# A change to a kernel

A Trainium2 kernel in raw Bass. Each change is traced through the code before it is run; then its result is given, and at the end why.

## The inputs

The reference program's inputs, by name, type and shape:

~~~text
x: float32 [8, 256, 256]
ctx_1024: float32 [8, 256, 256]
g_xattn: float32 [1]
g_ffn: float32 [1]
L0_xattn_Wq: float32 [256, 256]
L0_xattn_Wk: float32 [256, 256]
L0_xattn_Wv: float32 [256, 256]
L0_ffn_Wg: float32 [8, 256]
L0_ffn_W1: float32 [8, 512, 256]
L0_ffn_b1: float32 [8, 512]
L0_ffn_A1: float32 [8, 16, 256]
L0_ffn_B1: float32 [8, 512, 16]
L0_ffn_W2: float32 [8, 256, 512]
L0_ffn_b2: float32 [8, 256]
L0_ffn_A2: float32 [8, 16, 512]
L0_ffn_B2: float32 [8, 256, 16]
L0_ffn_W3: float32 [8, 512, 256]
L0_ffn_b3: float32 [8, 512]
L0_ffn_A3: float32 [8, 16, 256]
L0_ffn_B3: float32 [8, 512, 16]
~~~

## The kernel

This version passes the check below. Parts that the changes do not touch are left out, as marked.

~~~python
from contextlib import ExitStack
import numpy as np
import concourse.bass as bass
from concourse import mybir
F32 = mybir.dt.float32
F32R = mybir.dt.float32r
BF16 = mybir.dt.bfloat16
I32 = mybir.dt.int32
U32 = mybir.dt.uint32
ALU = mybir.AluOpType
ACT = mybir.ActivationFunctionType
AX = mybir.AxisListType.X
P = 128
B, S, D = 8, 256, 256
E, HID, R, K = 8, 512, 16, 2
TOK = B * S
NJ = TOK // P
CH = D // P
HC = HID // P
TPB = S // P
NT_SLOTS = TOK * K // P + E - 1
XBUF = 4
KJ = K * NJ
EPS = 1e-5
GAMMA = 0.96875
KINDS = 3
WCOL = CH * HID
UNITS = 2 * KINDS
UC = WCOL // 2
LCOL = D + HID
LROWS = 3 * R
NSTAGE = 4
BROWS = 3 * 32
BCOL = 2 * HID + D
C_TRI, C_IOTA, C_SEG = 0, P, 2 * P
C_HI = 3 * P
C_TILE = C_HI + KJ
C_E = C_TILE + NT_SLOTS
C_P = C_E + E
C_PAD = C_P + 1
C_END = C_PAD + 1
def flamingo(nc, x, ctxT, wqkv, tables, mask, gates_in, w_all, lora, biases, wgT, ident_in, consts, out):
    xn2_d = nc.dram_tensor("xn2_rows", (TOK, D), F32, kind="Internal").ap()
    x2_d = nc.dram_tensor("x2_rows", (TOK, D), F32, kind="Internal").ap()
    lora_d = nc.dram_tensor("lora_parts", (E, LROWS, KINDS * LCOL), F32, kind="Internal").ap()
    y_d = nc.dram_tensor("y_rows", (K * TOK, D), F32, kind="Internal").ap()
    whole = ExitStack()
    with whole:
        def sb(stack, name, shape, dt=F32):
            return stack.enter_context(nc.sbuf_tensor(name, shape, dt))
        def sem(name):
            return whole.enter_context(nc.semaphore(name))
        bank = [whole.enter_context(nc.psum_tensor(f"bank{i}", [P, 512], F32)) for i in range(8)]
        WH = sb(whole, "WH", [P, E * KINDS * WCOL], F32R)
        WL = sb(whole, "WL", [P, E * KINDS * WCOL], BF16)
        ident = sb(whole, "ident", [P, P])
        cst = sb(whole, "cst", [P, C_END])
        tg = sb(whole, "tg", [P, 2])
        M2 = sb(whole, "M2", [P, NJ, K])
# ... lines 60 to 67 left out
        x2 = [sb(early, f"x2_{p}", [P, TPB, D]) for p in range(2)]
# ... lines 69 to 71 left out
        xn2 = [sb(early, f"xn2_{p}", [P, TPB, D]) for p in range(2)]
# ... lines 73 to 80 left out
        LS = [sb(early, f"LS{i}", [LROWS, LCOL], F32R) for i in range(2)]
# ... lines 82 to 84 left out
        rs1 = sb(early, "rs1", [P, TPB]); nm1 = sb(early, "nm1", [P, TPB])
        st2 = sb(early, "st2", [P, TPB, 6]); mv2 = sb(early, "mv2", [P, TPB, 2])
        rs2 = sb(early, "rs2", [P, TPB]); nm2 = sb(early, "nm2", [P, TPB])
        L8 = sb(early, "L8", [P, TPB, E])
        M8 = sb(early, "M8", [P, TPB, 8])
        I8 = sb(early, "I8", [P, TPB, 8], U32)
        early.close()
        SEL = sb(whole, "SEL", [BROWS, E, P], BF16)
        B3 = sb(whole, "B3", [BROWS, BCOL], BF16)
        X2 = sb(whole, "X2", [P, NJ, D])
        gate = sb(whole, "gate", [P, K, NJ])
        gidx = sb(whole, "gidx", [P, NT_SLOTS], U32)
        sidx = sb(whole, "sidx", [P, NT_SLOTS], U32)
        eid = sb(whole, "eid", [1, NT_SLOTS], I32)
        route = ExitStack()
        braw = sb(route, "braw", [BROWS, BCOL]); bmid = sb(route, "bmid", [BROWS, BCOL], BF16)
        bhi = sb(route, "bhi", [BROWS, BCOL], BF16)
        tri = sb(route, "tri", [P, P], BF16); ones = sb(route, "ones", [P, P], BF16)
        idxf = sb(route, "idxf", [P, K, NJ])
        OH = sb(route, "OH", [P, K, E, NJ], BF16); H = sb(route, "H", [P, E, NJ], BF16)
        CNT = sb(route, "CNT", [P, E, NJ]); INC = sb(route, "INC", [P, E, NJ])
        ti = sb(route, "ti", [P, E], I32); ts = sb(route, "ts", [P, E], I32)
        nt = sb(route, "nt", [P, E]); tend = sb(route, "tend", [P, E]); base = sb(route, "base", [P, E])
        one8 = sb(route, "one8", [P, E])
        Z = sb(route, "Z", [P, E, NJ]); PO = sb(route, "PO", [P, E, NJ])
        PK = sb(route, "PK", [P, K, E, NJ]); pos = sb(route, "pos", [P, K, NJ])
# ... lines 111 to 113 left out
        AT = sb(route, "AT", [P, KJ, 3, NT_SLOTS], BF16)
        BS = sb(route, "BS", [P, KJ, P], BF16)
        SV = sb(route, "SV", [P, 3, NT_SLOTS]); val = sb(route, "val", [P, NT_SLOTS])
        gof = sb(route, "gof", [P, NT_SLOTS]); nh = sb(route, "nh", [P, NT_SLOTS])
        ET = sb(route, "ET", [1, NT_SLOTS, E]); ef = sb(route, "ef", [1, NT_SLOTS])
        dl = sb(route, "dl", [P, NJ]); e2 = sb(route, "e2", [P, NJ]); den = sb(route, "den", [P, NJ])
        wa = sb(route, "wa", [P, NJ]); wb = sb(route, "wb", [P, NJ])
        route.close()
        tiles = ExitStack()
        gi = [sb(tiles, f"gi{p}", [P, 1], U32) for p in range(2)]
        si = [sb(tiles, f"si{p}", [P, 1], U32) for p in range(2)]
        xg = [sb(tiles, f"xg{q}", [P, D]) for q in range(XBUF)]
        xh = [sb(tiles, f"xh{p}", [P, D], F32R) for p in range(2)]
        xl = [sb(tiles, f"xl{p}", [P, D], F32R) for p in range(2)]
        xb = [sb(tiles, f"xb{p}", [P, D], BF16) for p in range(2)]
        sl = sb(tiles, "sl", [P, HID]); g = sb(tiles, "g", [P, HID])
        gh = sb(tiles, "gh", [P, HID], F32R); gl = sb(tiles, "gl", [P, HID], F32R)
        gb = sb(tiles, "gb", [P, HID], BF16)
        ys = [sb(tiles, f"ys{p}", [P, D]) for p in range(2)]
        yk = [[sb(tiles, f"yk{p}{k}", [P, TPB, D]) for k in range(K)] for p in range(2)]
        tiles.close()
        s_waited = sem("s_waited")
        s_tab, s_gin, s_cst = sem("s_tab"), sem("s_gin"), sem("s_cst")
        s_xload, s_ctx = [sem(f"s_xload{p}") for p in range(2)], [sem(f"s_ctx{p}") for p in range(2)]
        s_stage = [sem(f"s_stage{i}") for i in range(NSTAGE)]
        s_lraw, s_lhi, s_lpart, s_lstore = sem("s_lraw"), sem("s_lhi"), sem("s_lpart"), sem("s_lstore")
        s_ls = [sem(f"s_ls{i}") for i in range(2)]
        s_store = [sem(f"s_store{p}") for p in range(2)]
        s_eps, s_tg = sem("s_eps"), sem("s_tg")
        s_unit, s_add, s_wh, s_wl = sem("s_unit"), sem("s_add"), sem("s_wh"), sem("s_wl")
# ... lines 144 to 147 left out
        s_mv2, s_sd2, s_nm2, s_xn2, s_xn2Tp, s_xn2T = (sem("s_mv2"), sem("s_sd2"), sem("s_nm2"), sem("s_xn2"), sem("s_xn2Tp"),
                                                 sem("s_xn2T"))
        s_logit, s_L = sem("s_logit"), sem("s_L")
        s_ln = sem("s_ln")
        s_top, s_two = sem("s_top"), sem("s_two")
        s_r = sem("s_r")
        s_braw, s_bzero, s_b = sem("s_braw"), sem("s_bzero"), sem("s_b")
        s_H, s_rank, s_at, s_slots = sem("s_H"), sem("s_rank"), sem("s_at"), sem("s_slots")
        s_routed, s_e2, s_dl = sem("s_routed"), sem("s_e2"), sem("s_dl")
        s_X2 = sem("s_X2")
        s_gi, s_si = sem("s_gi"), sem("s_si")
        s_xg = [sem(f"s_xg{q}") for q in range(XBUF)]
        s_xT, s_xh, s_xl, s_xb = sem("s_xT"), sem("s_xh"), sem("s_xl"), sem("s_xb")
        s_h1, s_h3, s_silu, s_g = sem("s_h1"), sem("s_h3"), sem("s_silu"), sem("s_g")
        s_gT, s_gh, s_gl, s_gb = sem("s_gT"), sem("s_gh"), sem("s_gl"), sem("s_gb")
        s_y, s_ys = sem("s_y"), sem("s_ys")
        s_scat = [sem(f"s_scat{p}") for p in range(2)]
        s_yk = [sem(f"s_yk{p}") for p in range(2)]
        s_sum, s_fin = sem("s_sum"), sem("s_fin")
        s_outd = sem("s_outd")
        block = whole.enter_context(nc.Block())
        pK, pQ, pV, pT, pS, pO = bank[:6]
        pW = bank[6:8]
        pL = pS[:, 3 * P:3 * P + TPB * E]
        def batch_steps(engine, step):
            for s in (0, 1):
                step(s, s % 2, True, s >= 1, False)
            with engine.Fori(1, B // 2) as r:
                for u in range(2):
                    step(2 * r + u, u, True, True, True)
            step(B, 0, False, True, True)
            step(B + 1, 1, False, False, True)
        def tile_steps(engine, step):
            turns = (NT_SLOTS - XBUF - (XBUF - 1)) // XBUF
            for i in range(XBUF):
                step(i, i, i == 0, True)
            with engine.Fori(1, turns + 1) as r:
                for q in range(XBUF):
                    step(XBUF * r + q, q, False, True)
            for i in range(XBUF * (turns + 1), NT_SLOTS):
                step(i, i % XBUF, False, i + 1 < NT_SLOTS)
        def half(s, u):
            return (s - u) // 2
        def pos_wait(eng, sm, val):
            if not isinstance(val, int) or val > 0:
                eng.wait_ge(sm, val)
        def settle(eng):
            eng.sem_inc(s_waited, 1)
        lspace = lambda e: WH[:, e * KINDS * WCOL:e * KINDS * WCOL + KINDS * LCOL]
# ... lines 197 to 202 left out
        def _(sp):
            sp.sem_inc(s_store[0], 32)
            sp.sem_inc(s_store[1], 32)
            def load_x(t, u):
                pos_wait(sp, s_x2, t - 1)
                settle(sp)
                if not isinstance(t, int) or t >= 2:
                    sp.wait_ge(s_store[1 - u], 32 * ((t + u) // 2))
                    settle(sp)
                sp.dma_start(xs[u][:], x[t]).then_inc(s_xload[u], 16)
            def load_ctx(t, u):
                pos_wait(sp, s_vproj, t - 1)
                settle(sp)
                sp.dma_start(cx[u][:], ctxT[t]).then_inc(s_ctx[u], 16)
            def load_units(s, u, kind):
                i = s * KINDS + kind
                lb = (u * KINDS + kind) % 2
                pos_wait(sp, s_unit, 2 * i - 2)
                if isinstance(i, int) and i == 0:
                    sp.wait_ge(s_lstore, 48)
                settle(sp)
                sp.dma_start(LS[lb][:, :].bitcast(F32), lora_d[s, :, kind * LCOL:(kind + 1) * LCOL]).then_inc(s_ls[lb], 16)
                for m in (2 * kind, 2 * kind + 1):
                    pos_wait(sp, s_wl, s * UNITS + m - NSTAGE + 1)
                    settle(sp)
                    b = (u * UNITS + m) % NSTAGE
# ... lines 229 to 237 left out
            def turn(t, u):
                more = not isinstance(t, int) or t < B
                load_units(t - 1, 1 - u, 0)
                if more:
                    load_ctx(t, u)
                load_units(t - 1, 1 - u, 1)
                if more:
                    load_x(t, u)
                load_units(t - 1, 1 - u, 2)
# ... lines 247 to 250 left out
            turn(B, 0)
            sp.dma_start(cst[:], consts).then_inc(s_cst, 16)
            for q in range(2):
                sp.wait_ge(s_store[q], 32 * (B // 2 + 1))
            sp.wait_ge(s_wl, E * UNITS)
            sp.wait_ge(s_L, B)
            sp.wait_ge(s_bzero, 1)
            for slot in range(3):
                sp.dma_start(braw[32 * slot:32 * slot + E, :], biases).then_inc(s_braw, 16)
            sp.dma_start(X2[:], x2_d.rearrange("(j p) d -> p j d", p=P)).then_inc(s_X2, 16)
            sp.wait_ge(s_scat[0], 16 * ((NT_SLOTS + 1) // 2))
            sp.wait_ge(s_scat[1], 16 * (NT_SLOTS // 2))
            def load(b, p):
                for k in range(K):
                    sp.dma_start(yk[p][k][:], y_d[bass.ds(k * TOK + b * S, S), :].rearrange("(t p) d -> p t d", p=P)
                                 ).then_inc(s_yk[p], 16)
            def store(b):
                sp.wait_ge(s_fin, b + 1)
                settle(sp)
                sp.dma_start(out[b].rearrange("(t p) d -> p t d", p=P), X2[:, bass.ds(b * TPB, TPB), :]).then_inc(s_outd, 16)
            load(0, 0)
            load(1, 1)
            with sp.Fori(0, B // 2 - 1) as r:
                for p in range(2):
                    store(2 * r + p)
                    load(2 * r + p + 2, p)
            store(B - 2)
            store(B - 1)
            sp.wait_ge(s_outd, 16 * B)
        @block.tensor
        def _(pe):
            pe.wait_ge(s_tab, 5 * 16)
            def unit(s, u, m):
                kind, n = m // 2, s * UNITS + m
                i, lb = s * KINDS + kind, (u * KINDS + kind) % 2
                if m % 2 == 0:
                    pe.wait_ge(s_ls[lb], 16 * ((i - lb) // 2 + 1))
                pos_wait(pe, s_add, n - 1)
                L = LS[lb]
                if kind < 2:
                    c = m % 2
                    last = nc.tensor.matmul(pW[m % 2][:, :], L[:, c * P:(c + 1) * P], L[:, D:LCOL], start=True, stop=True)
# ... lines 293 to 298 left out
            def transposes(src, sig):
                for t in range(TPB):
                    for c in range(CH):
                        last = nc.tensor.transpose(pT[:, c * S + t * P:c * S + (t + 1) * P], src[:, t, c * P:(c + 1) * P],
                                                   ident[:])
                last.then_inc(sig, 1)
            def step(s, u, one, two, three):
                def units(*ms):
                    for m in ms:
                        unit(s, u, m)
                late = isinstance(s, int) and s == 0
                if one:
                    pe.wait_ge(s_ctx[u], 16 * (half(s, u) + 1))
                    pos_wait(pe, s_krot, s)
                    for m in range(2):
                        for c in range(CH):
# ... lines 315 to 336 left out
                if two:
                    vv = v[1 - u]
                    pe.wait_ge(s_ret, s)
                    pe.wait_ge(s_v, s)
                    pos_wait(pe, s_x2, s - 1)
                    nc.tensor.matmul(pO[:, 0:D], ret[:, 0:P], vv[:, 0, :], start=True, stop=True)
                    nc.tensor.matmul(pO[:, D:2 * D], ret[:, P:2 * P], vv[:, 0, :], start=True, stop=False)
                    nc.tensor.matmul(pO[:, D:2 * D], ret[:, 2 * P:3 * P], vv[:, 1, :], start=False, stop=True
                                     ).then_inc(s_out, 1)
                if one:
                    if not late:
                        units(2)
                    pos_wait(pe, s_v, s)
                    for t in range(TPB):
                        for c in range(CH):
# ... lines 352 to 363 left out
                if one:
                    if not late:
                        units(3)
                    pe.wait_ge(s_xnT, s + 1)
                    pos_wait(pe, s_qrot, s)
                    for m in range(2):
                        for c in range(CH):
# ... lines 371 to 386 left out
            def x_transposes(i, q):
                pe.wait_ge(s_xg[q], 16 * ((i - q) // XBUF + 1))
                if not isinstance(i, int) or i > 0:
                    pe.wait_ge(s_xh, i)
                    pe.wait_ge(s_xb, i)
                    pe.wait_ge(s_xl, i)
                for c in range(CH):
                    last = nc.tensor.transpose(pX[:, c * P:(c + 1) * P], xg[q][:, c * P:(c + 1) * P], ident[:])
                last.then_inc(s_xT, 1)
            def up(dst, i, p, e, kind, sig):
                if kind == 0:
                    pos_wait(pe, s_silu, i)
                nc.tensor.matmul(dst[:, :], SEL[:].rearrange("p e q -> p (e q)")[:, bass.ds(e * P, P)],
                                 B3[:, kind * HID:(kind + 1) * HID], start=True, stop=False)
# ... lines 401 to 408 left out
            def g_transposes(i):
                pe.wait_ge(s_g, i + 1)
                for c in range(HC):
                    last = nc.tensor.transpose(pG[:, c * P:(c + 1) * P], g[:, c * P:(c + 1) * P], ident[:])
                last.then_inc(s_gT, 1)
            def down(i, e):
                pos_wait(pe, s_ys, i)
                nc.tensor.matmul(pY[:, 0:D], SEL[:].rearrange("p e q -> p (e q)")[:, bass.ds(e * P, P)], B3[:, 2 * HID:BCOL],
                                 start=True, stop=False)
                for part, (lhs, W, ready) in enumerate(((gh, WH, s_gh), (gl, WH, s_gl), (gb, WL, s_gb))):
                    pe.wait_ge(ready, i + 1)
                    for c in range(HC):
                        last = nc.tensor.matmul(pY[:, 0:D], lhs[:, c * P:(c + 1) * P],
                                                W[:, bass.ds(e * (UNITS * UC) + 4 * UC + c * D, D)],
                                                start=False, stop=(part == 2 and c == HC - 1))
                last.then_inc(s_y, 1)
            def expert(i):
                return pe.value_load(eid[0:1, bass.ds(i, 1)], min_val=0, max_val=E - 1)
            def tile(i, q, first, more):
                p = q % 2
                if more:
                    x_transposes(i + 1, (q + 1) % XBUF)
                e = expert(i)
                up(pH1, i, p, e, 0, s_h1)
                if not first:
                    g_transposes(i - 1)
                up(pH3, i, p, e, 1, s_h3)
                if not first:
                    down(i - 1, expert(i - 1))
            pe.wait_ge(s_routed, 1)
            pe.wait_ge(s_b, 1)
            x_transposes(0, 0)
# ... lines 441 to 444 left out
        def _(act):
            act.dma_start(lraw, lora).then_inc(s_lraw, 16)
            act.wait_ge(s_eps, 1)
            act.wait_ge(s_gin, 16)
            nc.scalar.activation(tg[:], gin[:], ACT.Tanh).then_inc(s_tg, 1)
            def rounded_factors():
                act.wait_ge(s_lraw, 16)
                nc.scalar.activation(lpart[0], lraw, ACT.Copy).then_inc(s_lhi, 1)
                for part, cols in ((1, lB), (2, lA)):
                    for a, b in cols:
                        last = nc.scalar.activation(lpart[part][:, a:b], lraw[:, a:b], ACT.Copy)
                    last.then_inc(s_lpart, 1)
                act.wait_ge(s_lpart, 2 + 2 * KINDS)
                for part in range(3):
                    act.dma_start(lora_d[:, part * R:(part + 1) * R, :], lpart[part].bitcast(F32)).then_inc(s_lstore, 16)
            def weight_hi(s, u, m):
                act.wait_ge(s_add, s * UNITS + m + 1)
                nc.scalar.activation(w_dst(WH, s, m), stage[(u * UNITS + m) % NSTAGE][:], ACT.Copy).then_inc(s_wh, 1)
            def normal(src, rs, nm, dst, sig):
                for t in range(TPB):
                    last = nc.scalar.activation(dst[:, t, :], src[:, t, :], ACT.Identity, scale=rs[:, t:t + 1],
                                                bias=nm[:, t:t + 1])
                last.then_inc(sig, 1)
            def step(s, u, one, two, three):
                if one:
                    act.wait_ge(s_mv1, s + 1)
                    nc.scalar.activation(sd1[:], mv1[:, :, 1], ACT.Sqrt, bias=eps_t[:]).then_inc(s_sd1, 1)
                    act.wait_ge(s_nm1, s + 1)
                    pos_wait(act, s_xnTp, s)
                    normal(xs[u], rs1, nm1, xn, s_xn)
                if isinstance(s, int) and s == 0:
# ... lines 476 to 488 left out
                if two:
                    q = 1 - u
                    if not one:
                        act.wait_ge(s_store[q], 32 * (B // 2))
                    act.wait_ge(s_mv2, s)
                    nc.scalar.activation(sd2[:], mv2[:, :, 1], ACT.Sqrt, bias=eps_t[:]).then_inc(s_sd2, 1)
                    act.wait_ge(s_nm2, s)
                    normal(x2[q], rs2, nm2, xn2[q], s_xn2)
                if one:
                    for m in range(0 if late else 2, 4):
                        weight_hi(s, u, m)
                if two:
                    rows = bass.ds((s - 1) * S, S)
                    act.wait_ge(s_x2, s)
                    act.wait_ge(s_xn2, s)
                    settle(act)
                    for rows_d, buf in ((x2_d, x2[q]), (xn2_d, xn2[q])):
                        act.dma_start(rows_d[rows, :].rearrange("(t p) d -> p t d", p=P), buf[:]).then_inc(s_store[q], 16)
                if one:
                    for m in range(4, UNITS):
                        weight_hi(s, u, m)
            batch_steps(act, step)
            act.wait_ge(s_dl, 1)
            nc.scalar.activation(e2[:], dl[:], ACT.Exp).then_inc(s_e2, 1)
            pX, pH1, pG = bank[0], bank[1], bank[3]
            def x_parts(i, p):
                act.wait_ge(s_xT, i + 1)
                pos_wait(act, s_h3, i - 1)
                nc.scalar.activation(xh[p][:], pX[:, 0:D], ACT.Copy).then_inc(s_xh, 1)
                nc.scalar.activation(xb[p][:], pX[:, 0:D], ACT.Copy).then_inc(s_xb, 1)
            def g_parts(i):
                act.wait_ge(s_gT, i + 1)
                pos_wait(act, s_y, i)
                nc.scalar.activation(gh[:], pG[:, :], ACT.Copy).then_inc(s_gh, 1)
                act.wait_ge(s_gh, i + 1)
                nc.scalar.activation(gb[:], gh[:].bitcast(F32), ACT.Copy).then_inc(s_gb, 1)
            def tile(i, q, first, more):
                p = q % 2
                if more:
                    x_parts(i + 1, 1 - p)
                if not first:
                    g_parts(i - 1)
                act.wait_ge(s_h1, i + 1)
                pos_wait(act, s_g, i)
                nc.scalar.activation(sl[:], pH1[:, :], ACT.Silu).then_inc(s_silu, 1)
            act.wait_ge(s_routed, 1)
            x_parts(0, 0)
            tile_steps(act, tile)
            g_parts(NT_SLOTS - 1)
        @block.gpsimd
        def _(pool):
            def weight_lo(s, u, m):
                pool.wait_ge(s_wh, s * UNITS + m + 1)
                nc.gpsimd.tensor_tensor(w_dst(WL, s, m), stage[(u * UNITS + m) % NSTAGE][:], w_dst(WH, s, m).bitcast(F32),
                                        ALU.subtract).then_inc(s_wl, 1)
            def rotated(dst, sig):
                nc.gpsimd.tensor_tensor(dst[:, 0, :], tA[:, 0, :], tB[:, 1, :], ALU.subtract).then_inc(sig, 1)
                nc.gpsimd.tensor_tensor(dst[:, 1, :], tA[:, 1, :], tB[:, 0, :], ALU.add).then_inc(sig, 1)
            nc.gpsimd.memset(eps_t[:], EPS).then_inc(s_eps, 1)
            pool.wait_ge(s_lhi, 1)
            for a, b in lB:
                nc.gpsimd.tensor_tensor(lpart[2][:, a:b], lraw[:, a:b], lpart[0][:, a:b].bitcast(F32), ALU.subtract
                                        ).then_inc(s_lpart, 1)
            def step(s, u, one, two, three):
                if one:
                    pool.wait_ge(s_krot, s + 1)
                    if two:
                        pool.wait_ge(s_scores, s)
                    rotated(kT, s_kT)
                    late = isinstance(s, int) and s == 0
                    if not late:
                        for m in range(4):
                            weight_lo(s, u, m)
                    pool.wait_ge(s_qrot, s + 1)
                    rotated(qT, s_qT)
                    for m in range(0 if late else 4, UNITS):
                        weight_lo(s, u, m)
            batch_steps(pool, step)
            pool.wait_ge(s_L, B)
            for q in range(2):
                pool.wait_ge(s_store[q], 32 * (B // 2 + 1))
            nc.gpsimd.memset(braw[:, :], 0.0).then_inc(s_bzero, 1)
            nc.gpsimd.memset(SEL[:], 0.0).then_inc(s_bzero, 1)
            pool.wait_ge(s_bzero, 2)
            for slot in range(3):
                part = SEL[32 * slot:32 * slot + E, :, :]
                nc.gpsimd.affine_select(out=part, in_=part, compare_op=ALU.not_equal, fill=1.0, base=0,
                                        pattern=[[-1, E], [0, P]], channel_multiplier=1).then_inc(s_bzero, 1)
            pool.wait_ge(s_bzero, 5)
            pool.wait_ge(s_braw, 48)
            nc.gpsimd.tensor_copy(bhi[:], braw[:]).then_inc(s_bzero, 1)
            nc.gpsimd.tensor_copy(B3[:], braw[:]).then_inc(s_bzero, 1)
            pool.wait_ge(s_bzero, 7)
            nc.gpsimd.tensor_tensor(braw[:], braw[:], bhi[:], ALU.subtract).then_inc(s_bzero, 1)
            pool.wait_ge(s_bzero, 8)
            nc.gpsimd.tensor_copy(bmid[:], braw[:]).then_inc(s_bzero, 1)
            pool.wait_ge(s_bzero, 9)
            nc.gpsimd.tensor_copy(B3[32:64, :], braw[32:64, :]).then_inc(s_bzero, 1)
            pool.wait_ge(s_bzero, 10)
            nc.gpsimd.tensor_tensor(B3[64:96, :], braw[64:96, :], bmid[64:96, :], ALU.subtract).then_inc(s_b, 1)
            pool.wait_ge(s_b, 1)
            def gather(i, q):
                pos_wait(pool, s_xT, i - XBUF + 1)
                p = q % 2
                if not isinstance(i, int) or i >= 2:
                    pool.wait_ge(s_xg[(q + 2) % XBUF], 16 * ((i - 2 - (q + 2) % XBUF) // XBUF + 1))
                nc.gpsimd.tensor_copy(gi[p][:], gidx[:, bass.ds(i, 1)]).then_inc(s_gi, 1)
                pool.wait_ge(s_gi, i + 1)
                settle(pool)
                nc.gpsimd.indirect_dma_start(out=xg[q][:], out_offset=None, in_=xn2_d,
                                             in_offset=bass.IndirectOffsetOnAxis(ap=gi[p][:, 0:1], axis=0)
                                             ).then_inc(s_xg[q], 16)
            def scatter(i, p):
                if not isinstance(i, int) or i >= 2:
                    pool.wait_ge(s_scat[p], 16 * half(i, p))
                nc.gpsimd.tensor_copy(si[p][:], sidx[:, bass.ds(i, 1)]).then_inc(s_si, 1)
                pool.wait_ge(s_si, i + 1)
                pool.wait_ge(s_ys, i + 1)
                settle(pool)
                nc.gpsimd.indirect_dma_start(out=y_d, out_offset=bass.IndirectOffsetOnAxis(ap=si[p][:, 0:1], axis=0),
                                             in_=ys[p][:], in_offset=None, bounds_check=K * TOK - 1,
                                             oob_is_err=False).then_inc(s_scat[p], 16)
            pool.wait_ge(s_routed, 1)
            for i in range(XBUF - 1):
                gather(i, i)
            def tile(i, q, first, more):
                if not isinstance(i, int) or i + XBUF - 1 < NT_SLOTS:
                    gather(i + (XBUF - 1), (q + XBUF - 1) % XBUF)
                if not first:
                    scatter(i - 1, (q + 1) % 2)
            tile_steps(pool, tile)
            scatter(NT_SLOTS - 1, (NT_SLOTS - 1) % 2)
        @block.vector
        def _(dve):
            def add(s, u, m):
                n, b = s * UNITS + m, (u * UNITS + m) % NSTAGE
                dve.wait_ge(s_unit, n + 1)
                dve.wait_ge(s_stage[b], 16 * ((n - b) // NSTAGE + 1))
                nc.vector.tensor_tensor(stage[b][:], pW[m % 2][:, :], stage[b][:], ALU.add).then_inc(s_add, 1)
            def rotate(bankt, which, sig):
                for dst, row in ((tA, 0), (tB, 1)):
                    t = tab[:, which + row, :].unsqueeze(1).to_broadcast([P, 2, S])
                    last = nc.vector.tensor_tensor(dst[:], bankt[:, :].rearrange("p (m t) -> p m t", m=2), t, ALU.mult)
                last.then_inc(sig, 1)
            def stats(src, st, mv, sig, n):
                for t in range(TPB):
                    last = nc.vector.bn_stats(st[:, t, :], src[:, t, :])
                last.then_inc(s_ln, 1)
                dve.wait_ge(s_ln, n + 1)
                settle(dve)
                for t in range(TPB):
                    last = nc.vector.bn_aggr(mv[:, t, :], st[:, t, :])
                last.then_inc(sig, 1)
            def scales(mv, sd, rs, nm, sig, n):
                nc.vector.reciprocal(rs[:], sd[:]).then_inc(s_ln, 1)
                dve.wait_ge(s_ln, n + 1)
                nc.vector.scalar_tensor_tensor(nm[:], mv[:, :, 0], -1.0, rs[:], ALU.mult, ALU.mult).then_inc(sig, 1)
            dve.wait_ge(s_xload[0], 16)
            stats(xs[0], st1, mv1, s_mv1, 0)
# ... lines 648 to 655 left out
            def step(s, u, one, two, three):
                first = isinstance(s, int) and s == 0
                ln = 4 * s - 2
                if one:
                    if not first:
                        dve.wait_ge(s_xload[u], 16 * (half(s, u) + 1))
                        dve.wait_ge(s_xn, s)
                        stats(xs[u], st1, mv1, s_mv1, ln)
# ... lines 664 to 666 left out
                    dve.wait_ge(s_kproj, s + 1)
                    pos_wait(dve, s_qT, 2 * s)
                    rotate(pK, 2, s_krot)
                if two:
                    dve.wait_ge(s_scores, s)
                    pos_wait(dve, s_out, s - 1)
                    nc.vector.tensor_tensor(ret[:, 0:2 * P], pS[:, 0:2 * P], msk[:], ALU.mult)
                    nc.vector.tensor_tensor(ret[:, 2 * P:3 * P], pS[:, 2 * P:3 * P], msk[:, 0:P], ALU.mult).then_inc(s_ret, 1)
                if one and not first:
                    add(s, u, 0)
                    add(s, u, 1)
                if two:
                    q = 1 - u
                    if not one:
                        dve.wait_ge(s_store[q], 32 * (B // 2))
                    dve.wait_ge(s_out, s)
                    nc.vector.scalar_tensor_tensor(x2[q][:].rearrange("p t d -> p (t d)"), pO[:, :], tg[:, 0:1],
                                                   xs[q][:].rearrange("p t d -> p (t d)"), ALU.mult, ALU.add
                                                   ).then_inc(s_x2, 1)
                    dve.wait_ge(s_x2, s)
                    pos_wait(dve, s_xn2, s - 1)
                    stats(x2[q], st2, mv2, s_mv2, ln)
                if one and not first:
# ... lines 690 to 693 left out
                if three:
# ... lines 695 to 707 left out
                    dve.wait_ge(s_top, 2 * b + 2)
                    nc.vector.tensor_copy(M2[:, bass.ds(b * TPB, TPB), :], M8[:, :, 0:K]).then_inc(s_two, 1)
                    nc.vector.tensor_copy(I2[:, bass.ds(b * TPB, TPB), :], I8[:, :, 0:K]).then_inc(s_two, 1)
                if one:
                    if not first:
# ... lines 713 to 719 left out
            done = [0]
            def then(ins):
                done[0] += 1
                ins.then_inc(s_r, 1)
                dve.wait_ge(s_r, done[0])
# ... lines 725 to 727 left out
            for q in range(2):
                dve.wait_ge(s_store[q], 32 * (B // 2 + 1))
            dve.wait_ge(s_cst, 16)
            nc.vector.tensor_tensor(dl[:], M2[:, :, 1], M2[:, :, 0], ALU.subtract).then_inc(s_dl, 1)
# ... lines 732 to 738 left out
            then(last)
            nc.vector.tensor_tensor(H[:], OH[:, 0], OH[:, 1], ALU.add).then_inc(s_H, 1)
            dve.wait_ge(s_rank, 1)
            flat = lambda t: t[:].rearrange("p e j -> p (e j)")
# ... lines 743 to 764 left out
            for c in range(4):
# ... lines 766 to 768 left out
                nc.vector.tensor_tensor(AT[:, r, 0, :], AT[:, r, 2, :],
                                        col(C_HI, KJ)[:, r].unsqueeze(2).to_broadcast([P, q, NT_SLOTS]), ALU.mult)
                nc.vector.tensor_scalar(AT[:, r, 1, :], AT[:, r, 2, :], col(C_P, 1), None, ALU.mult)
                nc.vector.tensor_tensor(BS[:, r, :], col(C_IOTA, P).unsqueeze(1).to_broadcast([P, q, P]),
                                        slf[:, r].unsqueeze(2).to_broadcast([P, q, P]), ALU.is_equal).then_inc(s_at, 1)
            then(nc.vector.tensor_tensor(ET[:], cst[0:1, C_TILE:C_TILE + NT_SLOTS].unsqueeze(2).to_broadcast([1, NT_SLOTS, E]),
                                         tend[0:1, :].unsqueeze(1).to_broadcast([1, NT_SLOTS, E]), ALU.is_ge))
            then(nc.vector.reduce_sum(ef[:], ET[:], axis=AX))
            then(nc.vector.tensor_scalar(eid[:], ef[:], float(E - 1), None, ALU.min))
            dve.wait_ge(s_e2, 1)
            then(nc.vector.tensor_scalar(den[:], e2[:], 1.0, None, ALU.add))
            then(nc.vector.reciprocal(wa[:], den[:]))
            then(nc.vector.tensor_tensor(wb[:], e2[:], wa[:], ALU.mult))
            nc.vector.tensor_scalar(gate[:, 0, :], wa[:], tg[:, 1:2], None, ALU.mult)
            nc.vector.tensor_scalar(gate[:, 1, :], wb[:], tg[:, 1:2], None, ALU.mult)
            dve.wait_ge(s_slots, 1)
            then(nc.vector.tensor_copy(SV[:].rearrange("p a i -> p (a i)"), pV[:, 0:3 * NT_SLOTS]))
            nc.vector.tensor_scalar(nh[:], SV[:, 2, :], -1.0, 1.0, ALU.mult, ALU.add)
            then(nc.vector.scalar_tensor_tensor(val[:], SV[:, 0, :], float(P), SV[:, 1, :], ALU.mult, ALU.add))
            then(nc.vector.tensor_scalar(gof[:], val[:], float(TOK), -float(TOK), ALU.is_ge, ALU.mult))
            then(nc.vector.tensor_tensor(gidx[:], gof[:], val[:], ALU.add))
            nc.vector.scalar_tensor_tensor(sidx[:], nh[:], col(C_PAD, 1), val[:], ALU.mult, ALU.add).then_inc(s_routed, 1)
            pX, pH3, pG, pY = bank[0], bank[2], bank[3], bank[4]
            def x_rest(i, p):
                dve.wait_ge(s_xh, i + 1)
                dve.wait_ge(s_xb, i + 1)
                nc.vector.tensor_tensor(xl[p][:], pX[:, 0:D], xh[p][:].bitcast(F32), ALU.subtract).then_inc(s_xl, 1)
            def g_rest(i):
                dve.wait_ge(s_gh, i + 1)
                nc.vector.tensor_tensor(gl[:], pG[:, :], gh[:].bitcast(F32), ALU.subtract).then_inc(s_gl, 1)
            def product(i):
                dve.wait_ge(s_silu, i + 1)
                dve.wait_ge(s_h3, i + 1)
                nc.vector.tensor_tensor(g[:], pH3[:, :], sl[:], ALU.mult).then_inc(s_g, 1)
            def result(i, p):
                dve.wait_ge(s_y, i + 1)
                if not isinstance(i, int) or i >= 2:
                    dve.wait_ge(s_scat[p], 16 * half(i, p))
                nc.vector.tensor_copy(ys[p][:], pY[:, 0:D]).then_inc(s_ys, 1)
            def tile(i, q, first, more):
                p = q % 2
                if more:
                    x_rest(i + 1, 1 - p)
                if not first:
                    g_rest(i - 1)
                product(i)
                if not first:
                    result(i - 1, 1 - p)
            x_rest(0, 0)
            tile_steps(dve, tile)
            g_rest(NT_SLOTS - 1)
            result(NT_SLOTS - 1, 0)
            dve.wait_ge(s_X2, 16)
            with dve.Fori(0, B // 2) as r:
                for p in range(2):
                    b = 2 * r + p
                    dve.wait_ge(s_yk[p], 16 * K * (r + 1))
                    for k in range(K):
                        for t in range(TPB):
                            xj = X2[:, bass.ds(b * TPB + t, 1), :].rearrange("p o d -> p (o d)")
                            last = nc.vector.scalar_tensor_tensor(xj, yk[p][k][:, t, :], gate[:, k, bass.ds(b * TPB + t, 1)],
                                                                  xj, ALU.mult, ALU.add)
                        last.then_inc(s_sum if k < K - 1 else s_fin, 1)
                        if k < K - 1:
                            dve.wait_ge(s_sum, b + 1)
def shape_tables():
    f = np.float32
    base = (np.arange(0, D, 2, dtype=f) + f(0.4 * D)) / f(1.4 * D)
    at = np.arange(S, dtype=f)
    scale = np.power(base[None, :], (at[:, None] / f(512.0))).astype(f)
    freqs = (f(1.0) / np.power(f(10000.0), np.arange(D // 2, dtype=f) / f(D // 2))).astype(f)
    angle = (at[:, None] * freqs[None, :]).astype(f)
    sin, cos = np.sin(angle).astype(f), np.cos(angle).astype(f)
    inv = f(1.0) / scale
    tabs = np.stack([cos * scale, sin * scale, cos * inv, sin * inv], 0)
    tabs = np.ascontiguousarray(tabs.transpose(2, 0, 1)).astype(f)
    u, v = np.arange(S, dtype=f)[None, :], np.arange(P, dtype=f)[:, None]
    first = np.where(u >= v, np.power(f(GAMMA), np.maximum(u - v, 0)), 0).astype(f)
    return tabs, first
def routing_constants():
    c = np.zeros((P, C_END), np.float32)
    p = np.arange(P)
    c[:, C_TRI:C_TRI + P] = p[:, None] < p[None, :]
    c[:, C_IOTA:C_IOTA + P] = p[None, :]
    c[:, C_SEG:C_SEG + P] = (p % NJ != 0)[None, :]
    c[:, C_HI:C_HI + KJ] = np.arange(KJ)[None, :]
    c[:, C_TILE:C_TILE + NT_SLOTS] = np.arange(NT_SLOTS)[None, :]
    c[:, C_E:C_E + E] = np.arange(E)[None, :]
    c[:, C_P] = p
    c[:, C_PAD] = K * TOK + p
    return c
def kernel(**inputs):
    import concourse.bacc as bacc
    from concourse.bass_utils import run_bass_kernel_spmd
    a = {k: np.asarray(v) for k, v in inputs.items()}
    order = np.concatenate([np.arange(0, D, 2), np.arange(1, D, 2)])
    chunks = lambda w: w.reshape(-1, P, w.shape[-1]).transpose(1, 0, 2).reshape(P, -1)
    qkv = np.stack([chunks(a["L0_xattn_Wq"].T[:, order]), chunks(a["L0_xattn_Wk"].T[:, order]),
                    chunks(a["L0_xattn_Wv"].T)], 1)
    f = lambda n: a["L0_ffn_" + n]
    w_all = np.stack([np.stack([chunks(f("W1")[e].T), chunks(f("W3")[e].T), chunks(f("W2")[e].T)]) for e in range(E)])
    w_all = w_all.reshape(E, KINDS, P, 2, UC).transpose(0, 1, 3, 2, 4).reshape(E, UNITS, P, UC)
    lora = np.concatenate([np.concatenate([f("A1")[e], f("B1")[e].T, f("A3")[e], f("B3")[e].T, f("A2")[e], f("B2")[e].T], 1)
                           for e in range(E)])
    tabs, mask = shape_tables()
    arrays = {
        "x": a["x"].reshape(B, TPB, P, D).transpose(0, 2, 1, 3),
        "ctxT": a["ctx_1024"].transpose(0, 2, 1).reshape(B, CH, P, S).transpose(0, 2, 1, 3),
        "wqkv": qkv.reshape(P, 3, CH, D),
        "tables": tabs,
        "mask": mask,
        "gates_in": np.broadcast_to(np.concatenate([a["g_xattn"], a["g_ffn"]])[None, :], (P, 2)),
        "w_all": w_all,
        "lora": lora,
        "biases": np.concatenate([f("b1"), f("b3"), f("b2")], 1),
        "wgT": chunks(f("Wg").T).reshape(P, CH, E),
        "ident": np.eye(P, dtype=np.float32),
        "consts": routing_constants(),
    }
    arrays = {k + "_in": np.ascontiguousarray(v) for k, v in arrays.items()}
    nc = bacc.Bacc("TRN2", target_bir_lowering=False, num_devices=1)
    args = [nc.dram_tensor(k, v.shape, mybir.dt.from_np(v.dtype), kind="ExternalInput").ap() for k, v in arrays.items()]
    out = nc.dram_tensor("out", (B, S, D), F32, kind="ExternalOutput").ap()
    flamingo(nc, *args, out)
    result = run_bass_kernel_spmd(nc, [arrays], core_ids=[0])
    return result.results[0]["out"]
~~~

## The check

Each version is built for the chip and then run in the instruction-level simulator with its race detector on. The run must end, and the outputs must be finite and agree with the reference within bounds. A version can fail by a data race, a semaphore race, a deadlock, NaN or inf, wrong values, a read of memory that it has not written, or a refusal by the build. The simulator fills memory that was never written with NaN and refuses most reads of bytes that still belong to an earlier tile.

## Change 1, to the kernel above

~~~diff
--- before.py
+++ after.py
@@ -40,10 +40,9 @@
 C_PAD = C_P + 1
 C_END = C_PAD + 1
 def flamingo(nc, x, ctxT, wqkv, tables, mask, gates_in, w_all, lora, biases, wgT, ident_in, consts, out):
-    xn2_d = nc.dram_tensor("xn2_rows", (TOK, D), F32, kind="Internal").ap()
-    x2_d = nc.dram_tensor("x2_rows", (TOK, D), F32, kind="Internal").ap()
+    xn2_d = nc.dram_tensor("xn2_rows", (TOK, D + K), F32, kind="Internal").ap()
+    out_rows = out.rearrange("b s d -> (b s) d")
     lora_d = nc.dram_tensor("lora_parts", (E, LROWS, KINDS * LCOL), F32, kind="Internal").ap()
-    y_d = nc.dram_tensor("y_rows", (K * TOK, D), F32, kind="Internal").ap()
     whole = ExitStack()
     with whole:
         def sb(stack, name, shape, dt=F32):
@@ -91,10 +90,10 @@
         early.close()
         SEL = sb(whole, "SEL", [BROWS, E, P], BF16)
         B3 = sb(whole, "B3", [BROWS, BCOL], BF16)
-        X2 = sb(whole, "X2", [P, NJ, D])
-        gate = sb(whole, "gate", [P, K, NJ])
+        gate = sb(whole, "gate", [P, NJ, K])
         gidx = sb(whole, "gidx", [P, NT_SLOTS], U32)
         sidx = sb(whole, "sidx", [P, NT_SLOTS], U32)
+        is1 = sb(whole, "is1", [P, NT_SLOTS]); is0 = sb(whole, "is0", [P, NT_SLOTS])
         eid = sb(whole, "eid", [1, NT_SLOTS], I32)
         route = ExitStack()
         braw = sb(route, "braw", [BROWS, BCOL]); bmid = sb(route, "bmid", [BROWS, BCOL], BF16)
@@ -122,7 +121,7 @@
         tiles = ExitStack()
         gi = [sb(tiles, f"gi{p}", [P, 1], U32) for p in range(2)]
         si = [sb(tiles, f"si{p}", [P, 1], U32) for p in range(2)]
-        xg = [sb(tiles, f"xg{q}", [P, D]) for q in range(XBUF)]
+        xg = [sb(tiles, f"xg{q}", [P, D + K]) for q in range(XBUF)]
         xh = [sb(tiles, f"xh{p}", [P, D], F32R) for p in range(2)]
         xl = [sb(tiles, f"xl{p}", [P, D], F32R) for p in range(2)]
         xb = [sb(tiles, f"xb{p}", [P, D], BF16) for p in range(2)]
@@ -130,7 +129,7 @@
         gh = sb(tiles, "gh", [P, HID], F32R); gl = sb(tiles, "gl", [P, HID], F32R)
         gb = sb(tiles, "gb", [P, HID], BF16)
         ys = [sb(tiles, f"ys{p}", [P, D]) for p in range(2)]
-        yk = [[sb(tiles, f"yk{p}{k}", [P, TPB, D]) for k in range(K)] for p in range(2)]
+        g0 = sb(tiles, "g0", [P, 1]); gs = [sb(tiles, f"gs{q}", [P, 1]) for q in range(XBUF)]
         tiles.close()
         s_waited = sem("s_waited")
         s_tab, s_gin, s_cst = sem("s_tab"), sem("s_gin"), sem("s_cst")
@@ -154,7 +153,7 @@
         s_braw, s_bzero, s_b = sem("s_braw"), sem("s_bzero"), sem("s_b")
         s_H, s_rank, s_at, s_slots = sem("s_H"), sem("s_rank"), sem("s_at"), sem("s_slots")
         s_routed, s_e2, s_dl = sem("s_routed"), sem("s_e2"), sem("s_dl")
-        s_X2 = sem("s_X2")
+        s_gates, s_gates_d, s_g0, s_gs = sem("s_gates"), sem("s_gates_d"), sem("s_g0"), sem("s_gs")
         s_gi, s_si = sem("s_gi"), sem("s_si")
         s_xg = [sem(f"s_xg{q}") for q in range(XBUF)]
         s_xT, s_xh, s_xl, s_xb = sem("s_xT"), sem("s_xh"), sem("s_xl"), sem("s_xb")
@@ -162,9 +161,6 @@
         s_gT, s_gh, s_gl, s_gb = sem("s_gT"), sem("s_gh"), sem("s_gl"), sem("s_gb")
         s_y, s_ys = sem("s_y"), sem("s_ys")
         s_scat = [sem(f"s_scat{p}") for p in range(2)]
-        s_yk = [sem(f"s_yk{p}") for p in range(2)]
-        s_sum, s_fin = sem("s_sum"), sem("s_fin")
-        s_outd = sem("s_outd")
         block = whole.enter_context(nc.Block())
         pK, pQ, pV, pT, pS, pO = bank[:6]
         pW = bank[6:8]
@@ -257,26 +253,11 @@
             sp.wait_ge(s_bzero, 1)
             for slot in range(3):
                 sp.dma_start(braw[32 * slot:32 * slot + E, :], biases).then_inc(s_braw, 16)
-            sp.dma_start(X2[:], x2_d.rearrange("(j p) d -> p j d", p=P)).then_inc(s_X2, 16)
+            sp.wait_ge(s_gates, 1)
+            sp.dma_start(xn2_d[:, D:D + K].rearrange("(j p) k -> p j k", p=P), gate[:]).then_inc(s_gates_d, 16)
+            sp.wait_ge(s_gates_d, 16)
             sp.wait_ge(s_scat[0], 16 * ((NT_SLOTS + 1) // 2))
             sp.wait_ge(s_scat[1], 16 * (NT_SLOTS // 2))
-            def load(b, p):
-                for k in range(K):
-                    sp.dma_start(yk[p][k][:], y_d[bass.ds(k * TOK + b * S, S), :].rearrange("(t p) d -> p t d", p=P)
-                                 ).then_inc(s_yk[p], 16)
-            def store(b):
-                sp.wait_ge(s_fin, b + 1)
-                settle(sp)
-                sp.dma_start(out[b].rearrange("(t p) d -> p t d", p=P), X2[:, bass.ds(b * TPB, TPB), :]).then_inc(s_outd, 16)
-            load(0, 0)
-            load(1, 1)
-            with sp.Fori(0, B // 2 - 1) as r:
-                for p in range(2):
-                    store(2 * r + p)
-                    load(2 * r + p + 2, p)
-            store(B - 2)
-            store(B - 1)
-            sp.wait_ge(s_outd, 16 * B)
         @block.tensor
         def _(pe):
             pe.wait_ge(s_tab, 5 * 16)
@@ -502,8 +483,8 @@
                     act.wait_ge(s_x2, s)
                     act.wait_ge(s_xn2, s)
                     settle(act)
-                    for rows_d, buf in ((x2_d, x2[q]), (xn2_d, xn2[q])):
-                        act.dma_start(rows_d[rows, :].rearrange("(t p) d -> p t d", p=P), buf[:]).then_inc(s_store[q], 16)
+                    for rows_d, buf in ((out_rows, x2[q]), (xn2_d, xn2[q])):
+                        act.dma_start(rows_d[rows, 0:D].rearrange("(t p) d -> p t d", p=P), buf[:]).then_inc(s_store[q], 16)
                 if one:
                     for m in range(4, UNITS):
                         weight_hi(s, u, m)
@@ -589,6 +570,7 @@
             pool.wait_ge(s_b, 1)
             def gather(i, q):
                 pos_wait(pool, s_xT, i - XBUF + 1)
+                pos_wait(pool, s_gs, i - XBUF + 1)
                 p = q % 2
                 if not isinstance(i, int) or i >= 2:
                     pool.wait_ge(s_xg[(q + 2) % XBUF], 16 * ((i - 2 - (q + 2) % XBUF) // XBUF + 1))
@@ -599,16 +581,17 @@
                                              in_offset=bass.IndirectOffsetOnAxis(ap=gi[p][:, 0:1], axis=0)
                                              ).then_inc(s_xg[q], 16)
             def scatter(i, p):
-                if not isinstance(i, int) or i >= 2:
-                    pool.wait_ge(s_scat[p], 16 * half(i, p))
+                if not isinstance(i, int) or i >= 1:
+                    pool.wait_ge(s_scat[1 - p], 16 * ((i + p) // 2))
                 nc.gpsimd.tensor_copy(si[p][:], sidx[:, bass.ds(i, 1)]).then_inc(s_si, 1)
                 pool.wait_ge(s_si, i + 1)
                 pool.wait_ge(s_ys, i + 1)
                 settle(pool)
-                nc.gpsimd.indirect_dma_start(out=y_d, out_offset=bass.IndirectOffsetOnAxis(ap=si[p][:, 0:1], axis=0),
-                                             in_=ys[p][:], in_offset=None, bounds_check=K * TOK - 1,
-                                             oob_is_err=False).then_inc(s_scat[p], 16)
+                nc.gpsimd.indirect_dma_start(out=out_rows, out_offset=bass.IndirectOffsetOnAxis(ap=si[p][:, 0:1], axis=0),
+                                             in_=ys[p][:], in_offset=None, bounds_check=TOK - 1,
+                                             oob_is_err=False, compute_op=ALU.add).then_inc(s_scat[p], 16)
             pool.wait_ge(s_routed, 1)
+            pool.wait_ge(s_gates_d, 16)
             for i in range(XBUF - 1):
                 gather(i, i)
             def tile(i, q, first, more):
@@ -779,16 +762,25 @@
             then(nc.vector.tensor_scalar(den[:], e2[:], 1.0, None, ALU.add))
             then(nc.vector.reciprocal(wa[:], den[:]))
             then(nc.vector.tensor_tensor(wb[:], e2[:], wa[:], ALU.mult))
-            nc.vector.tensor_scalar(gate[:, 0, :], wa[:], tg[:, 1:2], None, ALU.mult)
-            nc.vector.tensor_scalar(gate[:, 1, :], wb[:], tg[:, 1:2], None, ALU.mult)
+            nc.vector.tensor_scalar(gate[:, :, 0], wa[:], tg[:, 1:2], None, ALU.mult)
+            nc.vector.tensor_scalar(gate[:, :, 1], wb[:], tg[:, 1:2], None, ALU.mult).then_inc(s_gates, 1)
             dve.wait_ge(s_slots, 1)
             then(nc.vector.tensor_copy(SV[:].rearrange("p a i -> p (a i)"), pV[:, 0:3 * NT_SLOTS]))
             nc.vector.tensor_scalar(nh[:], SV[:, 2, :], -1.0, 1.0, ALU.mult, ALU.add)
             then(nc.vector.scalar_tensor_tensor(val[:], SV[:, 0, :], float(P), SV[:, 1, :], ALU.mult, ALU.add))
-            then(nc.vector.tensor_scalar(gof[:], val[:], float(TOK), -float(TOK), ALU.is_ge, ALU.mult))
-            then(nc.vector.tensor_tensor(gidx[:], gof[:], val[:], ALU.add))
-            nc.vector.scalar_tensor_tensor(sidx[:], nh[:], col(C_PAD, 1), val[:], ALU.mult, ALU.add).then_inc(s_routed, 1)
+            then(nc.vector.tensor_scalar(is1[:], val[:], float(TOK), None, ALU.is_ge))
+            nc.vector.tensor_scalar(is0[:], is1[:], -1.0, 1.0, ALU.mult, ALU.add)
+            then(nc.vector.scalar_tensor_tensor(gof[:], is1[:], -float(TOK), val[:], ALU.mult, ALU.add))
+            nc.vector.tensor_copy(gidx[:], gof[:])
+            nc.vector.scalar_tensor_tensor(sidx[:], nh[:], col(C_PAD, 1), gof[:], ALU.mult, ALU.add).then_inc(s_routed, 1)
             pX, pH3, pG, pY = bank[0], bank[2], bank[3], bank[4]
+            def gates_of(i, q):
+                dve.wait_ge(s_xg[q], 16 * ((i - q) // XBUF + 1))
+                pos_wait(dve, s_gs, i)
+                nc.vector.tensor_tensor(g0[:], xg[q][:, D:D + 1], is0[:, bass.ds(i, 1)], ALU.mult).then_inc(s_g0, 1)
+                dve.wait_ge(s_g0, i + 1)
+                nc.vector.scalar_tensor_tensor(gs[q][:], xg[q][:, D + 1:D + 2], is1[:, bass.ds(i, 1)], g0[:],
+                                               ALU.mult, ALU.add).then_inc(s_gs, 1)
             def x_rest(i, p):
                 dve.wait_ge(s_xh, i + 1)
                 dve.wait_ge(s_xb, i + 1)
@@ -800,37 +792,28 @@
                 dve.wait_ge(s_silu, i + 1)
                 dve.wait_ge(s_h3, i + 1)
                 nc.vector.tensor_tensor(g[:], pH3[:, :], sl[:], ALU.mult).then_inc(s_g, 1)
-            def result(i, p):
+            def result(i, q):
+                p = q % 2
                 dve.wait_ge(s_y, i + 1)
                 if not isinstance(i, int) or i >= 2:
                     dve.wait_ge(s_scat[p], 16 * half(i, p))
-                nc.vector.tensor_copy(ys[p][:], pY[:, 0:D]).then_inc(s_ys, 1)
+                nc.vector.tensor_scalar(ys[p][:], pY[:, 0:D], gs[q][:], None, ALU.mult).then_inc(s_ys, 1)
             def tile(i, q, first, more):
                 p = q % 2
                 if more:
                     x_rest(i + 1, 1 - p)
+                    gates_of(i + 1, (q + 1) % XBUF)
                 if not first:
                     g_rest(i - 1)
                 product(i)
                 if not first:
-                    result(i - 1, 1 - p)
+                    result(i - 1, (q - 1) % XBUF)
+            dve.wait_ge(s_routed, 1)
             x_rest(0, 0)
+            gates_of(0, 0)
             tile_steps(dve, tile)
             g_rest(NT_SLOTS - 1)
-            result(NT_SLOTS - 1, 0)
-            dve.wait_ge(s_X2, 16)
-            with dve.Fori(0, B // 2) as r:
-                for p in range(2):
-                    b = 2 * r + p
-                    dve.wait_ge(s_yk[p], 16 * K * (r + 1))
-                    for k in range(K):
-                        for t in range(TPB):
-                            xj = X2[:, bass.ds(b * TPB + t, 1), :].rearrange("p o d -> p (o d)")
-                            last = nc.vector.scalar_tensor_tensor(xj, yk[p][k][:, t, :], gate[:, k, bass.ds(b * TPB + t, 1)],
-                                                                  xj, ALU.mult, ALU.add)
-                        last.then_inc(s_sum if k < K - 1 else s_fin, 1)
-                        if k < K - 1:
-                            dve.wait_ge(s_sum, b + 1)
+            result(NT_SLOTS - 1, (NT_SLOTS - 1) % XBUF)
 def shape_tables():
     f = np.float32
     base = (np.arange(0, D, 2, dtype=f) + f(0.4 * D)) / f(1.4 * D)
@@ -855,7 +838,7 @@
     c[:, C_TILE:C_TILE + NT_SLOTS] = np.arange(NT_SLOTS)[None, :]
     c[:, C_E:C_E + E] = np.arange(E)[None, :]
     c[:, C_P] = p
-    c[:, C_PAD] = K * TOK + p
+    c[:, C_PAD] = TOK + p
     return c
 def kernel(**inputs):
     import concourse.bacc as bacc
~~~

### Trace

1. The hunks, in order.
 - `xn2_d` becomes (TOK, D+K). `x2_d` and `y_d` go. `out_rows` views `out` as (B S) by D.
 - `X2` goes, `gate` becomes [P, NJ, K], and `is1` and `is0` come in. The `route` and `tiles` buffers therefore lie lower.
 - `xg` widens to 258 columns. `yk` goes; `g0` and `gs[4]` come in.
 - Semaphores `s_gates`, `s_gates_d`, `s_g0`, `s_gs` replace `s_X2`, `s_yk`, `s_sum`, `s_fin`, `s_outd`.
 - SP stores `gate` into the last two columns of `xn2_d` and loses the final load and store loop.
 - ACT stores `x2[q]` to `out_rows` and `xn2[q]` to columns 0:D.
 - Pool: `gather` also waits on `s_gs`; `scatter` accumulates into `out_rows` and waits on the other parity.
 - DVE: the routing arithmetic changes, `gates_of` is added, `result` scales, and the final sum goes.
 - `C_PAD` becomes TOK + p.

2. Constants: TOK 2048, NJ 16, NT_SLOTS 32+7 = 39, XBUF 4, turns (39-4-3)//4 = 8. Tiles 0..3 are static, r = 1..8 gives 4..35, and the tail is 36..38.

3. Is every row of `out` written before the accumulate reads it? ACT stores 256 rows per batch for 8 batches. `s_store[q]` starts at 32 and gains 4 times 32, reaching 160. Pool passes `pool.wait_ge(s_store[q], 32 * (B // 2 + 1))`, which is 160, for both q. That full total admits no partial completion, so base values precede scatter 0.

4. Can two accumulates overlap? The Trainium skill's DMA page says nothing holds the bytes between an accumulating DMA's read and write, so each needs the earlier one's semaphore. The wait is `s_scat[1 - p] >= 16 * ((i + p) // 2)`. For i=1, p=1 it is s_scat[0] ≥ 16, scatter 0. For i=2 it is s_scat[1] ≥ 16, scatter 1. For i=3 it is s_scat[0] ≥ 32, scatters 0 and 2. For i=20 it is s_scat[1] ≥ 160, the ten odd scatters up to 19. For i=38 it is s_scat[1] ≥ 304, nineteen odd ones. Each scatter follows its predecessor's completion, so one is in flight at a time.

5. The removed wait protected `si[p]` from scatter i-2. Scatter i-1 waited for i-2 on the same Pool stream before scatter i copies into `si[p]`. Nothing is lost. `ys[p]` keeps the DVE wait `s_scat[p] >= 16 * half(i, p)`.

6. Duplicate indices in one accumulate would lose an addend. A slot serves one expert, and a token's two choices are distinct experts, so a row occurs once per tile. A padding slot has SV = 0, so val 0, is1 0, gof 0, nh 1, and sidx = 2048 + p, above `bounds_check=TOK - 1`; it is skipped. A valid slot has nh 0 and sidx = gof = val - 2048·is1, a row in 0..2047. The old 4096 + p and the new 2048 + p match their bounds.

7. Routing order on DVE: `is1` is closed by `then`. `is0` is followed by the `gof` instruction, whose `then` waits on a later completion in a strict FIFO engine. `gidx` reads `gof` after that wait, and `sidx` increments `s_routed`. Both `is0` and `is1` are written before `gates_of(0, 0)`.

8. Gate layout: `gate[p, j, k]` goes to row j·128 + p. `M2` is filled at b·TPB + t, token b·256 + t·128 + p, the same j. The two gate writes precede `s_gates` in FIFO order, the increment sitting on the second. SP waits `s_gates` ≥ 1, then stores; Pool waits `s_gates_d` ≥ 16 before any gather. Columns 0:D were stored under `s_store`. All 258 columns are therefore written when `in_=xn2_d` is read, and the out tile is 258 wide.

9. Does SP's new wait starve anyone? The braw DMAs are issued before it, as are the cst load and its own `s_wl`, `s_L` waits. DVE reaches `s_gates` needing `s_e2`, `s_rank` and routing work, none of which is a later SP action. No cycle.

10. Is `xg[q]` free before refill? Gather i waits s_xT and s_gs at i-3. For i=4 that is s_gs ≥ 1, `gates_of(0)`; for i=38 it is 35, `gates_of(34)`. Both use the right slot. Cycle check: Pool tile i issues gather i+3 and needs `gates_of(i-1)`, made in DVE tile i-2. That tile needs gather i-1 and xh(i-1), issued earlier, and its result(i-3) needs scatter i-5, older than Pool tile i. It progresses.

11. `gates_of` index: tile i=4r+3 calls (4r+4, 0), waiting s_xg[0] ≥ 16(r+2), gathers 0, 4, ..., 4r+4. Right. `g0` reuse waits `s_gs` ≥ i, and its read waits `s_g0` ≥ i+1.

12. `gs` read: `result(i - 1, (q - 1) % XBUF)`. For tile 4, q=0, slot 3 holds gates 3. In tile i, `gates_of(i+1)` waits s_gs ≥ i+1, covering gates i-1. Tile 38 has no such call; result(37) is covered by tile 37's wait ≥ 38. What of result(38), slot 2, for which DVE never waits s_gs ≥ 39? Later DVE operations such as `g_rest(36)` and `product(37)` signal PE in FIFO order, and DVE then waits `s_y` from `down(37)`, so gates 38 has completed. Reuse by gates i+4: result(i) signals `s_ys`, PE's `down(i+1)` waits for it, and result(i+1), in tile i+2, waits for that `s_y`, before tile i+3 writes.

13. The moved SBUF bytes. `X2` took 16384 bytes, and `is1` and `is0` add 312, so `braw`, `bmid`, `bhi` now fall where `X2` lay over early buffers. Pool memsets `braw` after `s_L` ≥ 8 and both `s_store` totals, after its own weight reads. DVE touches `L8`, `M8`, `I8` after `s_L`, yet those are the last of `early`, behind x2, xn2 and LS (14 KiB) plus the left-out declarations; Pool's buffers end near 15.5 KiB. The left-out early sizes and DVE lines 725-727 are not guessed at.

14. `tiles` over `route`: xg begins over `braw`, which Pool finished before `s_b`. ys, g0 and gs sit near 18 to 20 KiB, over `AT`, which PE has read before `s_slots`, awaited by DVE ahead of `s_routed`. `gate` is in `whole`, so no tile buffer overlays it.

15. Legality: the accumulate is issued from gpsimd, where the Trainium skill's DMA page places it. `result` takes one PSUM tensor with an SBUF pointer scalar on DVE. `g0` and `gs` are [P,1] fp32 in SBUF. SP's last waits are 320 and 304, equal to twenty and nineteen scatters.

16. Values: is0·gate0 + is1·gate1 picks the gate of choice k; padding rows use finite row 0 and are dropped. x2 + g·y0 + g·y1 is the old sum.

17. Forecast: no fault found. The riskiest new access is the accumulate into `out`, closed by `pool.wait_ge(s_scat[1 - p], 16 * ((i + p) // 2))` and the `s_store` totals; the remaining doubt is the shifted overlay on partly unseen early buffers.

Verdict before the run: it passes the check (chance of passing: 84 in 100).

### Result

The version passed the check.

## Why change 1 passed

A near version failed with a data race:

~~~text
RaceCondition: Single-core race (core 0)
WRITE(g0) without proper synchronization with prior op READ(g0) which is DVE instruction #320, but this WRITE is only synchronized with DVE instructions through #319.
Prior Instruction I-3994 : DVE TensorScalarPtr wait:S[s_g0]>=1 out=[dt.float32@gs0_set:[[1, 128], [1, 1]]] in=[dt.float32@xg0_set+257:[[258, 128], [1, 1]], dt.float32@is1_set:[[39, 128], [1, 1]], dt.float32@g0_set:[[1, 128], [1, 1]]] op0=AluOpType.mult reverse0=False op1=AluOpType.add reverse1=False apply_transpose=False is_tensor_scalar_addr=False is_scalar_tensor_tensor=True is_tensor_tensor_scan=False negate_second_output=False  update:S[s_gs]++1
[cut]
~~~

From that version to this one:

~~~diff
--- before.py
+++ after.py
@@ -777,4 +777,5 @@
             def gates_of(i, q):
                 dve.wait_ge(s_xg[q], 16 * ((i - q) // XBUF + 1))
+                pos_wait(dve, s_gs, i)
                 nc.vector.tensor_tensor(g0[:], xg[q][:, D:D + 1], is0[:, bass.ds(i, 1)], ALU.mult).then_inc(s_g0, 1)
                 dve.wait_ge(s_g0, i + 1)
~~~

The new one-column buffer `g0` is the easiest place to break. Each `gates_of` call writes it with `tensor_tensor`, then reads it as the last operand of the `scalar_tensor_tensor` into `gs[q]`. `gs` has four buffers; `g0` has one, so every call overwrites what the previous call read.

`dve.wait_ge(s_g0, i + 1)` orders only the write before its read. The reuse is ordered by `pos_wait(dve, s_gs, i)`: the read increments `s_gs`, so call i starts its write after reads 0 to i-1 have completed. Call 0 needs no wait; call 38 waits for 38.

The near version differs by that line alone. Its message names the pair: a WRITE of `g0` against READ #320, the instruction with `update:S[s_gs]++1`, with synchronization reaching only #319. #319 is likely the `g0` write covered by `s_g0`.

The deciding rule comes from the message: the checker does not take VectorE's program order as ordering a write after an earlier read. The Trainium skill's VectorE page shows stale same-engine read-after-write without a wait. It measures no write-after-read, so harm on a chip from the near version is unclear and not run.

The accumulates also hold: `pool.wait_ge(s_scat[1 - p], 16 * ((i + p) // 2))` leaves one in flight.

The trace in hindsight. Step 11 decided it, in one clause: "`g0` reuse waits `s_gs` ≥ i", the very line the near version lacks. Step 17 ranked the accumulate as riskiest, though the near version broke at `g0`. The counts hold on recount: 160 for `s_store`, 304 for scatter 38, 16(r+2) for `s_xg[0]`, 320 and 304 at the end. Step 13 rests on left-out `early` declarations, and step 14 on left-out `route` declarations and the left-out lines that increment `s_slots`. The pass settles both overlays for the simulator only.

To carry over. When a change adds a single-buffered scratch tile written and read on one engine each iteration, check for a wait that covers the read, or an explicit drain, before the next write, as well as one between write and read.
